# A change to a kernel

A Trainium2 kernel in Tile for eight cores. Each change is traced through the code before it is run; then its result is given, and at the end why.

## The inputs

From the reference program:

~~~python
kernel_name = 'mk_decoder_postln_d1_seqx_r4_3c8a14'
~~~

The reference program's inputs, by name, type and shape, before any split over the cores:

~~~text
x: bfloat16 [16, 128, 256]
ctx_1024: bfloat16 [16, 128, 256]
L0_attn_wq: bfloat16 [16, 256, 16]
L0_attn_bq: bfloat16 [16, 1, 16]
L0_attn_wk: bfloat16 [16, 256, 16]
L0_attn_bk: bfloat16 [16, 1, 16]
L0_attn_wv: bfloat16 [16, 256, 16]
L0_attn_bv: bfloat16 [16, 1, 16]
L0_attn_wo: bfloat16 [256, 256]
L0_attn_bo: bfloat16 [256]
L0_xattn_w: bfloat16 [256]
L0_xattn_u: bfloat16 [256]
L0_ffn_Wg: bfloat16 [8, 256]
L0_ffn_W1: bfloat16 [8, 256, 1024]
L0_ffn_b1: bfloat16 [8, 1024]
L0_ffn_W2: bfloat16 [8, 1024, 256]
L0_ffn_b2: bfloat16 [8, 256]
~~~

## The kernel

This version passes the check below.

~~~python
import math
import concourse.bass as bass
import concourse.tile as tile
from concourse import mybir
F32 = mybir.dt.float32
BF = mybir.dt.bfloat16
ALU = mybir.AluOpType
ACT = mybir.ActivationFunctionType
AX = mybir.AxisListType
P = 128
NB = 2
NE = 8
SPLIT = 3
EPS = 1e-5
def input_shard_spec():
    allc = ("core_a", "core_b", "hbm")
    return {"x": (allc, None, None), "ctx_1024": (allc, None, None)}
def kernel(tc, ins, outs):
    nc = tc.nc
    out = outs[0]
    x, ctx = ins["x"], ins["ctx_1024"]
    wq, wk, wv = ins["L0_attn_wq"], ins["L0_attn_wk"], ins["L0_attn_wv"]
    bq, bk, bv = ins["L0_attn_bq"], ins["L0_attn_bk"], ins["L0_attn_bv"]
    wo, bo = ins["L0_attn_wo"], ins["L0_attn_bo"]
    xw, xu = ins["L0_xattn_w"], ins["L0_xattn_u"]
    Wg, W1, b1, W2, b2 = (ins["L0_ffn_" + k] for k in ("Wg", "W1", "b1", "W2", "b2"))
    with (
        tc.sbuf_pool(name="const", bufs=1) as cp,
        tc.sbuf_pool(name="wts", bufs=1) as wp,
        tc.sbuf_pool(name="work", bufs=1) as sp,
        tc.sbuf_pool(name="gel", bufs=3) as gp,
        tc.psum_pool(name="ps", bufs=1) as pp,
    ):
        def psum(k, shape, dt=F32):
            return pp.tile(shape, dt, name=f"bank{k}", tag=f"bank{k}")
        def sb(shape, dt, name):
            return sp.tile(shape, dt, name=name)
        bqk_row = cp.tile([P, 2, 256], BF, name="bqk_row")
        bvo_row = cp.tile([P, 2, 256], BF, name="bvo_row")
        jt = cp.tile([P, 256], BF, name="jt")
        nhalf = cp.tile([P, 1], F32, name="nhalf")
        e0 = cp.tile([P, P], BF, name="e0")
        ident = cp.tile([P, P], BF, name="ident")
        nident = cp.tile([P, P], BF, name="nident")
        identf = cp.tile([P, P], F32, name="identf")
        for t_, v in ((ident, 1.0), (nident, -1.0), (identf, 1.0)):
            nc.gpsimd.memset(t_[:], 0.0)
            nc.gpsimd.affine_select(out=t_[:], in_=t_[:], compare_op=ALU.not_equal, fill=v,
                                    base=0, pattern=[[-1, P]], channel_multiplier=1)
        x_sb = [sb([P, 256], BF, f"x_sb{b}") for b in range(NB)]
        wq_sb, wk_sb, wv_sb = (sb([P, 16, 2, 16], BF, n) for n in ("wq_sb", "wk_sb", "wv_sb"))
        svB = sb([4, P], BF, "svB")
        ctx_sb = sb([P, NB, 256], BF, "ctx_sb")
        wo_sb = sb([P, 2, 256], BF, "wo_sb")
        w1_sb = [wp.tile([P, 2, 1024], BF, name=f"w1_{e}") for e in range(NE)]
        w2_sb = [wp.tile([P, 8, 256], BF, name=f"w2_{e}") for e in range(NE)]
        wg_sb = sb([NE, 256], BF, "wg_sb")
        b1_sb = sb([64, P], BF, "b1_sb")
        b2_sb = sb([NE, 256], BF, "b2_sb")
        def load_qkv(eng, dst, src):
            eng.dma_start(out=dst[:].rearrange("p h j e -> p h (j e)"), in_=src.rearrange("h (p j) e -> p h (j e)", j=2))
        def setup():
            nc.vector.memset(nhalf[:], -0.5)
            nc.vector.memset(bqk_row[:], 0.0)
            nc.vector.memset(jt[:], 0.0)
            nc.vector.memset(bvo_row[:], 0.0)
            nc.vector.memset(e0[:], 0.0)
            nc.vector.memset(e0[0:1, :], 1.0)
        def loads():
            nc.sync.dma_start(out=x_sb[0][:], in_=x[0])
            load_qkv(nc.scalar, wk_sb, wk)
            nc.sync.dma_start(out=bqk_row[0:1, 1, :], in_=bk.rearrange("h o e -> o (h e)"))
            load_qkv(nc.scalar, wq_sb, wq)
            nc.sync.dma_start(out=bqk_row[0:1, 0, :], in_=bq.rearrange("h o e -> o (h e)"))
            nc.sync.dma_start(out=x_sb[1][:], in_=x[1])
            load_qkv(nc.sync, wv_sb, wv)
            nc.sync.dma_start(out=bvo_row[0:1, 0, :], in_=bv.rearrange("h o e -> o (h e)"))
            nc.sync.dma_start(out=wo_sb[:], in_=wo.rearrange("(c p) i -> p c i", p=P))
            nc.sync.dma_start(out=bvo_row[0:1, 1, :], in_=bo.rearrange("(o d) -> o d", o=1))
            nc.sync.dma_start(out=ctx_sb[:], in_=ctx.rearrange("b t d -> t b d"))
            for e in range(NE):
                nc.sync.dma_start(out=w1_sb[e][:], in_=W1[e].rearrange("(k p) f -> p k f", p=P))
                if e == 0:
                    nc.sync.dma_start(out=b1_sb[:], in_=b1.rearrange("e (f p) -> (e f) p", p=P))
                    nc.sync.dma_start(out=wg_sb[:], in_=Wg[:, :])
                    nc.sync.dma_start(out=b2_sb[:], in_=b2[:, :])
                nc.sync.dma_start(out=w2_sb[e][:], in_=W2[e].rearrange("(f p) d -> p f d", p=P))
        nc.gpsimd.dma_start(out=svB[0:2, :], in_=xw.rearrange("(c p) -> c p", c=2))
        nc.gpsimd.dma_start(out=svB[2:4, :], in_=xu.rearrange("(c p) -> c p", c=2))
        mask = cp.tile([P, 2], F32, name="mask")
        warm = cp.tile([P, 1], F32, name="warm")
        ebase = cp.tile([P, NE], F32, name="ebase")
        nc.gpsimd.memset(ebase[:], math.e)
        v1 = [sb([P, 16, 17], BF, f"v1_{b}") for b in range(NB)]
        for b in range(NB):
            nc.gpsimd.memset(v1[b][:, :, 16:17], 1.0)
        tm1 = cp.tile([P, P], F32, name="tm1")
        nc.gpsimd.iota(tm1[:, 1:P], pattern=[[1, P - 1]], base=0, channel_multiplier=0,
                       allow_small_or_imprecise_dtypes=True)
        nc.gpsimd.memset(tm1[:, 0:1], 0.0)
        As = [sb([P, 2, P], BF, f"As{b}") for b in range(NB)]
        Bs = [sb([P, 2, P], BF, f"Bs{b}") for b in range(NB)]
        st = [sb([P, 9], F32, f"st{i}") for i in range(6)]
        for t_ in As + Bs:
            nc.gpsimd.memset(t_[:, :, 0:2], 0.0)
        for t_ in st:
            nc.gpsimd.memset(t_[:, 6:8], 0.0)
            nc.gpsimd.memset(t_[:, 8:9], 256 * EPS)
        def ln_stats(i, src):
            nc.vector.bn_stats(st[i][:, 0:6], src)
            return ln_aggr(i)
        def ln_aggr(i):
            mv = sb([P, 2], F32, f"mv{i}")
            nc.vector.bn_aggr(mv[:], st[i][:])
            rstd = sb([P, 1], F32, f"rstd{i}")
            nc.gpsimd.tensor_tensor(out=rstd[:], in0=mv[:, 1:2], in1=nhalf[:], op=ALU.pow)
            return mv, rstd
        def ln_apply(ms, src, dst):
            nc.vector.tensor_scalar(out=dst, in0=src, scalar1=ms[0][:, 0:1], scalar2=ms[1][:], op0=ALU.subtract, op1=ALU.mult)
        xT = [sb([P, 2, P], BF, f"xT{b}") for b in range(NB)]
        qT = [sb([P, 2, P], BF, f"qT{b}") for b in range(NB)]
        km = [sb([P, 2, 2, P], BF, f"km{b}") for b in range(NB)]
        m = [sb([P, 16], BF, f"m{b}") for b in range(NB)]
        PT = [sb([P, 4, 4, P], BF, f"PT{b}") for b in range(NB)]
        ps_s, ps_t, ps_o, ps_y, ps_x1, ps_y2, ps_x2 = {}, {}, {}, {}, {}, {}, {}
        x1, x2, lnv = {}, {}, {}
        wq_c = sb([P, 2, 256], BF, "wq_c")
        wk_c = sb([P, 2, 256], BF, "wk_c")
        def junk(n, k, w=256):
            ps = psum(k, [P, 256])
            for _ in range(n):
                nc.tensor.matmul(ps[:, 0:w], lhsT=jt[:, 0:P], rhs=jt[:, 0:w], start=True, stop=True)
        def masks():
            for par in range(2):
                nc.vector.reduce_sum(mask[:, par:par + 1], ident[:].rearrange("p (a b e) -> p b a e", b=2, e=16)[:, par], axis=AX.XY)
        def xpose(b, k):
            ps = psum(k, [P, 2, P], BF)
            for j in range(2):
                nc.tensor.transpose(ps[:, j], x_sb[b][:].rearrange("p (d j) -> p j d", j=2)[:, j], ident[:])
            (nc.scalar.copy if b else nc.vector.tensor_copy)(xT[b][:], ps[:])
        def wcopy(dst, src):
            nc.vector.tensor_copy(dst[:].rearrange("p j (h e) -> p j h e", e=16), src[:].rearrange("p h j e -> p j h e"))
        def proj(b, w_c, i, g, dst):
            gs = slice(g * P, (g + 1) * P)
            for j in range(2):
                nc.tensor.matmul(dst, lhsT=w_c[:, j, gs], rhs=xT[b][:, j], start=(j == 0), stop=False)
            nc.tensor.matmul(dst, lhsT=bqk_row[:, i, gs], rhs=e0[:], start=False, stop=True)
        def proj_q(b, k):
            ps = psum(k, [P, 2, P])
            for g in range(2):
                proj(b, wq_c, 0, g, ps[:, g])
            nc.scalar.copy(qT[b][:], ps[:])
        ps_k = {}
        def proj_k(b, g, k):
            ps_k[b, g] = psum(k, [P, P])
            proj(b, wk_c, 1, g, ps_k[b, g][:])
        def kmask(b, g, act):
            if act:
                for par in range(2):
                    nc.scalar.activation(km[b][:, par, g], ps_k[b, g][:], ACT.Copy, scale=mask[:, par:par + 1])
            else:
                nc.vector.tensor_tensor(out=km[b][:, :, g], in0=ps_k[b, g][:].unsqueeze(1).to_broadcast([P, 2, P]),
                                        in1=mask[:].unsqueeze(2).to_broadcast([P, 2, P]), op=ALU.mult)
        ps_v = {}
        def proj_v(b, k):
            ps_v[b] = psum(k, [P, 16, 16])
            for j in range(2):
                nc.tensor.matmul(ps_v[b][:], lhsT=xT[b][:, j], rhs=wv_sb[:, :, j, :], start=(j == 0), stop=False)
            nc.tensor.matmul(ps_v[b][:], lhsT=e0[:], rhs=bvo_row[:, 0].rearrange("p (h e) -> p h e", e=16), start=False, stop=True)
        def v_copy(b):
            (nc.scalar.copy if b else nc.vector.tensor_copy)(v1[b][:, :, 0:16], ps_v[b][:])
        woT = sb([P, 2, 256], BF, "woT")
        ctxT = sb([P, 2, NB, P], BF, "ctxT")
        ed = sb([P, 2, 2], F32, "ed")
        eu = sb([P, 2], F32, "eu")
        tme = sb([P, 2, P], F32, "tme")
        svT = sb([P, 4], F32, "svT")
        ps_wo = {}
        def out_weights(k):
            ps_wo[0] = psum(k, [P, 2, 256], BF)
            for c in range(2):
                for i in range(2):
                    nc.tensor.transpose(ps_wo[0][:, i, c * P:(c + 1) * P], wo_sb[:, c, i * P:(i + 1) * P], ident[:])
        def wo_copy():
            nc.scalar.copy(woT[:], ps_wo[0][:])
        def scan_weights(k):
            ps_sv = psum(k, [P, 4], BF)
            nc.tensor.transpose(ps_sv[:], svB[:], ident[:4, :4])
            nc.scalar.copy(svT[:], ps_sv[:])
        def scan_exps():
            nc.scalar.activation(eu[:], svT[:, 2:4], ACT.Exp)
            nc.scalar.activation(ed[:, 0], svT[:, 0:2], ACT.Exp, scale=-1.0)
            nc.scalar.activation(ed[:, 1], svT[:, 0:2], ACT.Exp)
            for c in range(2):
                nc.gpsimd.tensor_scalar(out=tme[:, c], in0=tm1[:], scalar1=eu[:, c:c + 1], scalar2=None, op0=ALU.mult)
        def ctx_xpose(k):
            ps_ct = psum(k, [P, 2, NB, P], BF)
            ps_wo[1] = ps_ct
            for c in range(2):
                for b in range(NB):
                    nc.tensor.transpose(ps_ct[:, c, b], ctx_sb[:, b, c * P:(c + 1) * P], ident[:])
        def ctx_copy():
            nc.vector.tensor_copy(ctxT[:], ps_wo[1][:])
        def score(b, r, k):
            rows = slice(32 * r, 32 * r + 32)
            ps_s[b, r] = psum(k, [P, 2, 2, P])
            for g in range(2):
                nc.tensor.matmul(ps_s[b, r][:, g], lhsT=qT[b][rows, g], rhs=km[b][rows, :, g], start=True, stop=True)
        def rowmax(b, r):
            nc.vector.reduce_max(m[b][:, 4 * r:4 * r + 4].rearrange("p (g h) -> p g h", g=2), ps_s[b, r][:], axis=AX.X)
        def score_t(b, r, k):
            rows = slice(32 * r, 32 * r + 32)
            ps_t[b, r] = psum(k, [P, 4, P])
            for i in range(4):
                nc.tensor.matmul(ps_t[b, r][:, i], lhsT=km[b][rows, i % 2, i // 2], rhs=qT[b][rows, i // 2],
                                 start=(i == 0), stop=False, skip_group_check=True)
        def submax(b, r, exp=True):
            for i in range(4):
                nc.tensor.matmul(ps_t[b, r][:, i], lhsT=m[b][:, 4 * r + i:4 * r + i + 1].to_broadcast([P, P]), rhs=nident[:],
                                 start=False, stop=(i == 3), skip_group_check=True)
            if exp:
                softexp(b, r)
        def softexp(b, r):
            nc.scalar.activation(PT[b][:, r], ps_t[b, r][:], ACT.Exp, scale=0.25)
        def pv(b, r, k):
            if r == 0:
                ps_o[b] = psum(k, [P, 16, 17])
            for i in range(4):
                h = 8 * (i // 2) + 2 * r + i % 2
                nc.tensor.matmul(ps_o[b][:, h], lhsT=PT[b][:, r, i], rhs=v1[b][:, h], start=True, stop=True)
        att, attT = {}, {}
        rs = {}
        def recip(b):
            rs[b] = sb([P, 16, 1], F32, f"rs{b}")
            nc.vector.reciprocal(rs[b][:], ps_o[b][:, :, 16:17])
        def normalize(b):
            att[b] = sb([P, 16, 16], BF, f"att{b}")
            nc.vector.tensor_tensor(out=att[b][:], in0=ps_o[b][:, :, 0:16], in1=rs[b][:].to_broadcast([P, 16, 16]), op=ALU.mult)
        def y_init(b, k):
            ps_y[b] = psum(k, [P, 256])
            nc.tensor.matmul(ps_y[b][:], lhsT=ident[:], rhs=x_sb[b][:], start=True, stop=False)
            nc.tensor.matmul(ps_y[b][:], lhsT=e0[:], rhs=bvo_row[:, 1], start=False, stop=False)
        def att_xpose(b, k):
            ps_at = psum(k, [P, 2, P], BF)
            for c in range(2):
                nc.tensor.transpose(ps_at[:, c], att[b][:].rearrange("p h e -> p (h e)")[:, c * P:(c + 1) * P], ident[:])
            attT[b] = sb([P, 2, P], BF, f"attT{b}")
            nc.scalar.copy(attT[b][:], ps_at[:])
        def y_proj(b):
            for c in range(2):
                nc.tensor.matmul(ps_y[b][:], lhsT=attT[b][:, c], rhs=woT[:, c], start=False, stop=(c == 1))
        def ln1_stats(b):
            lnv[b] = ln_stats(b, ps_y[b][:])
        def ln1(b):
            x1[b] = sb([P, 256], F32, f"x1_{b}")
            ln_apply(lnv[b], ps_y[b][:], x1[b][:])
        def x1_xpose(b, k):
            ps_x1[b] = psum(k, [P, 2, P])
            for c in range(2):
                nc.tensor.transpose(ps_x1[b][:, c], x1[b][:, c * P:(c + 1) * P], identf[:])
        EK, ENK, x1T, KV, T1, Y = ([sb([P, 2, P], BF, f"{n}{b}") for b in range(NB)] for n in ("EK", "ENK", "x1T", "KV", "T1_", "Y"))
        def exps(b):
            for c in range(2):
                nc.scalar.activation(ENK[b][:, c], ps_x1[b][:, c], ACT.Exp, scale=-1.0, bias=svT[:, 2 + c:3 + c])
            nc.scalar.activation(EK[b][:], ps_x1[b][:], ACT.Exp)
            nc.gpsimd.tensor_tensor(out=T1[b][:], in0=EK[b][:], in1=tme[:], op=ALU.mult)
        def x1_copy(b):
            (nc.vector.tensor_copy if b else nc.scalar.copy)(x1T[b][:], ps_x1[b][:])
        def scan(b, dst, i, src, c):
            nc.vector.tensor_tensor_scan(out=dst[b][:, c, 2:P], data0=ed[:, i, c:c + 1].to_broadcast([P, P - 2]),
                                         data1=src[b][:, c, 1:P - 1], initial=0.0, op0=ALU.mult, op1=ALU.add)
        def scan_b(b, cs=(0, 1)):
            for c in cs:
                scan(b, Bs, 1, ENK, c)
        def kv(b):
            nc.vector.tensor_tensor(out=KV[b][:], in0=EK[b][:], in1=ctxT[:, :, b], op=ALU.mult)
        def kvb(b):
            nc.vector.tensor_tensor(out=Y[b][:], in0=KV[b][:], in1=Bs[b][:], op=ALU.mult)
        def scan_a(b, cs=(0, 1)):
            for c in cs:
                scan(b, As, 0, KV, c)
        def y2_part(b, t_, k=None, last=False):
            if k is not None:
                ps_y2[b] = psum(k, [P, 2, P])
            for c in range(2):
                nc.tensor.matmul(ps_y2[b][:, c], lhsT=t_[b][:, c], rhs=ident[:], start=(k is not None and c == 0),
                                 stop=(last and c == 1), skip_group_check=True)
        def ln2_bn(b):
            nc.vector.bn_stats(st[2 + b][:, 0:6], ps_y2[b][:].rearrange("p c d -> p (c d)"))
        def ln2_aggr(b):
            lnv[b] = ln_aggr(2 + b)
        def ln2_stats(b):
            lnv[b] = ln_stats(2 + b, ps_y2[b][:].rearrange("p c d -> p (c d)"))
        def ln2(b):
            x2[b] = sb([P, 256], BF, f"x2_{b}")
            ln_apply(lnv[b], ps_y2[b][:].rearrange("p c d -> p (c d)"), x2[b][:])
        x2T = [sb([P, 2, P], BF, f"x2T{b}") for b in range(NB)]
        x2TT = sb([P, 2, NB, P], BF, "x2TT")
        def x2_xpose(b, k):
            ps = psum(k, [P, 2, P], BF)
            for c in range(2):
                nc.tensor.transpose(ps[:, c], x2[b][:, c * P:(c + 1) * P], ident[:])
            nc.vector.tensor_copy(x2TT[:, :, b], ps[:])
        wgT = sb([P, 2, NE], BF, "wgT")
        b1T = sb([P, 64], F32, "b1T")
        def ffn_weights(k):
            ps = psum(k, [P, 80], BF)
            for c in range(2):
                nc.tensor.transpose(ps[:, c * NE:(c + 1) * NE], wg_sb[:, c * P:(c + 1) * P], ident[:NE, :NE])
            nc.tensor.transpose(ps[:, 16:80], b1_sb[:], ident[:64, :64])
            nc.scalar.copy(wgT[:], ps[:, 0:16].rearrange("p (c e) -> p c e", c=2))
            nc.scalar.copy(b1T[:], ps[:, 16:80])
        G, acc, ge, GT = {}, {}, {}, {}
        def gate1(b, k):
            ps_lg = psum(k, [P, NE])
            for c in range(2):
                nc.tensor.matmul(ps_lg[:], lhsT=x2TT[:, c, b], rhs=wgT[:, c], start=(c == 0), stop=(c == 1))
            mx = sb([P, 1], F32, f"mx{b}")
            nc.vector.reduce_max(mx[:], ps_lg[:], axis=AX.X)
            lg = sb([P, NE], F32, f"lg{b}")
            nc.vector.tensor_scalar(out=lg[:], in0=ps_lg[:], scalar1=mx[:], scalar2=None, op0=ALU.subtract)
            ge[b] = sb([P, NE], F32, f"ge{b}")
            nc.gpsimd.tensor_tensor(out=ge[b][:], in0=ebase[:], in1=lg[:], op=ALU.pow)
        def gate2(b):
            gs = sb([P, 1], F32, f"gs{b}")
            nc.vector.reduce_sum(gs[:], ge[b][:], axis=AX.X)
            nc.vector.reciprocal(gs[:], gs[:])
            G[b] = sb([P, NE], F32, f"G{b}")
            nc.vector.tensor_scalar(out=G[b][:], in0=ge[b][:], scalar1=gs[:], scalar2=None, op0=ALU.mult)
        def gate3(b, k):
            ps_gt = psum(k, [NE, P])
            nc.tensor.transpose(ps_gt[:], G[b][:], identf[:])
            GT[b] = sb([NE, P], BF, f"GT{b}")
            nc.vector.tensor_copy(GT[b][:], ps_gt[:])
        def gate4(b, k):
            ps_b = psum(k, [P, 256])
            nc.tensor.matmul(ps_b[:], lhsT=GT[b][:], rhs=b2_sb[:], start=True, stop=True)
            nc.vector.tensor_tensor(out=acc[b][:], in0=ps_b[:], in1=acc[b][:], op=ALU.add)
        gel, ps_e = {}, {}
        segs = [(e, (0,)) for e in range(SPLIT)] + [(e, (0, 1)) for e in range(SPLIT, NE)] + [(e, (1,)) for e in range(SPLIT)]
        units = [(s, u) for s in range(len(segs)) for u in range(2 * len(segs[s][1]))]
        def fts(s):
            return 4 // len(segs[s][1])
        def up(i):
            s, u = units[i]
            e, bs = segs[s]
            n, w = len(bs), fts(s)
            if u == 0:
                gel[s] = gp.tile([P, 8, n, P], BF, name="gel", tag="gel")
            ps_h = psum(i % 3, [P, w, n, P])
            rhs = x2TT[:] if n == 2 else x2TT[:, :, bs[0]:bs[0] + 1]
            for f in range(w):
                ft = w * u + f
                for k in range(2):
                    nc.tensor.matmul(ps_h[:, f], lhsT=w1_sb[e][:, k, ft * P:(ft + 1) * P], rhs=rhs[:, k], start=(k == 0), stop=(k == 1))
            for f in range(w):
                ft = w * u + f
                nc.scalar.activation(gel[s][:, ft], ps_h[:, f], ACT.Gelu_apprx_tanh, bias=b1T[:, e * 8 + ft:e * 8 + ft + 1])
        def down(i):
            s, u = units[i]
            e, bs = segs[s]
            w = fts(s)
            for j, b in enumerate(bs):
                if u == 0:
                    ps_e[b] = psum(3 + 2 * b + s % 2, [P, 256])
                for ft in range(w * u, w * u + w):
                    nc.tensor.matmul(ps_e[b][:], lhsT=gel[s][:, ft, j], rhs=w2_sb[e][:, ft], start=(ft == 0), stop=(ft == 7))
            if w * u + w == 8:
                for b in bs:
                    prev = acc.get(b, x2[b])
                    if b not in acc:
                        acc[b] = sb([P, 256], F32, f"acc{b}")
                    nc.vector.scalar_tensor_tensor(out=acc[b][:], in0=ps_e[b][:], scalar=G[b][:, e:e + 1], in1=prev[:], op0=ALU.mult, op1=ALU.add)
        def finish(b, halves):
            mine = sb([P, 256], BF, f"mine{b}")
            if halves == 1:
                ms = ln_stats(4 + b, acc[b][:])
            else:
                nc.scalar.activation(warm[:], nhalf[:], ACT.Abs_reciprocal_sqrt)
                nc.vector.bn_stats(st[4 + b][:, 0:6], acc[b][:])
                ms = (sb([P, 2], F32, f"mv{4 + b}"), sb([P, 1], F32, f"rstd{4 + b}"))
                nc.vector.bn_aggr(ms[0][:], st[4 + b][:])
                nc.scalar.activation(ms[1][:], ms[0][:, 1:2], ACT.Abs_reciprocal_sqrt)
            ln_apply(ms, acc[b][:], mine[:])
            n = P // halves
            every = [sb([P, 8, 256], BF, f"every{b}_{h}") for h in range(halves)]
            for h in range(halves):
                rows = slice(h * n, (h + 1) * n)
                with tc.collective(replica_groups=[list(range(8))], shared_outs=[every[h][rows]], sems=1, stream=b + h) as cc:
                    (recv,) = cc.sems
                    cc.remote_dma_broadcast_einops(every[h][rows], mine[rows], remote_sem=recv, repeat="R p f -> S p R f")
                    cc.wait_inc(recv, 16, acquire=[every[h][rows]])
            for h in range(halves):
                rows = slice(h * n, (h + 1) * n)
                nc.sync.dma_start(out=out.rearrange("(r b) t d -> b t r d", b=NB)[b, rows], in_=every[h][rows])
        ET = mybir.EngineType
        with tc.manual_schedule(engines={ET.PE, ET.Activation, ET.DVE, ET.SP}):
            setup()
            loads()
            nc.scalar.activation(warm[:], nhalf[:], ACT.Exp)
            junk(7, 6)
            masks()
            xpose(0, 2)
            junk(5, 6)
            wcopy(wk_c, wk_sb)
            proj_k(0, 0, 1)
            proj_k(0, 1, 3)
            wcopy(wq_c, wq_sb)
            proj_q(0, 0)
            kmask(0, 0, False)
            kmask(0, 1, False)
            xpose(1, 2)
            proj_v(0, 7)
            v_copy(0)
            scan_weights(4)
            scan_exps()
            for r in range(4):
                score(0, r, r)
            for r in (0, 2, 1):
                score_t(0, r, 4 + r)
            rowmax(0, 0)
            out_weights(7)
            wo_copy()
            submax(0, 0)
            score_t(0, 3, 0)
            rowmax(0, 1)
            submax(0, 1)
            proj_q(1, 7)
            rowmax(0, 2)
            submax(0, 2)
            proj_k(1, 0, 1)
            proj_k(1, 1, 2)
            rowmax(0, 3)
            submax(0, 3)
            kmask(1, 0, False)
            kmask(1, 1, False)
            pv(0, 0, 4)
            pv(0, 1, 4)
            score(1, 0, 7)
            score(1, 1, 1)
            score(1, 2, 2)
            score(1, 3, 3)
            score_t(1, 0, 5)
            score_t(1, 1, 6)
            score_t(1, 2, 0)
            rowmax(1, 0)
            pv(0, 2, 4)
            pv(0, 3, 4)
            recip(0)
            normalize(0)
            submax(1, 0)
            rowmax(1, 1)
            att_xpose(0, 4)
            score_t(1, 3, 7)
            y_init(0, 5)
            y_proj(0)
            submax(1, 1)
            rowmax(1, 2)
            submax(1, 2)
            ln1_stats(0)
            proj_v(1, 4)
            v_copy(1)
            ctx_xpose(1)
            rowmax(1, 3)
            submax(1, 3)
            junk(3, 4)
            ln1(0)
            ctx_copy()
            x1_xpose(0, 2)
            exps(0)
            for r in range(4):
                pv(1, r, 3)
            y_init(1, 6)
            junk(4, 5)
            recip(1)
            normalize(1)
            att_xpose(1, 1)
            scan_b(0)
            x1_copy(0)
            junk(3, 5)
            y_proj(1)
            kv(0)
            kvb(0)
            y2_part(0, x1T, 0)
            y2_part(0, T1)
            y2_part(0, Y)
            ffn_weights(1)
            scan_a(0, (0,))
            ln1_stats(1)
            scan_a(0, (1,))
            junk(3, 5)
            y2_part(0, As, last=True)
            ln2_bn(0)
            ln2_aggr(0)
            ln1(1)
            junk(5, 5)
            x1_xpose(1, 7)
            exps(1)
            nc.scalar.activation(warm[:], nhalf[:], ACT.Gelu_apprx_tanh)
            junk(3, 5)
            ln2(0)
            x2_xpose(0, 3)
            gate1(0, 4)
            scan_b(1)
            kv(1)
            kvb(1)
            x1_copy(1)
            scan_a(1)
            extra = {
                3: [lambda: y2_part(1, x1T, 5), lambda: y2_part(1, T1), lambda: y2_part(1, Y), lambda: y2_part(1, As, last=True),
                    lambda: ln2_stats(1), lambda: gate2(0), lambda: ln2(1)],
                5: [lambda: gate3(0, 6), lambda: x2_xpose(1, 7)],
                6: [lambda: gate4(0, 6), lambda: gate1(1, 7)],
                8: [lambda: gate2(1)],
                9: [lambda: gate3(1, 7)],
                12: [lambda: gate4(1, 7)],
            }
            n = len(units)
            lag = 2
            done0 = 2 * SPLIT + 4 * (NE - SPLIT)
            for i in range(n + lag):
                if i < n:
                    up(i)
                for f in extra.get(i, []):
                    f()
                if i >= lag:
                    down(i - lag)
                    if i - lag == done0 - 1:
                        finish(0, 1)
            finish(1, 2)
~~~

## The check

Each version is built for the chip and then run in the instruction-level simulator with its race detector on. The run must end, and the outputs must be finite and agree with the reference within bounds. A version can fail by a data race, a semaphore race, a deadlock, NaN or inf, wrong values, a read of memory that it has not written, or a refusal by the build. The simulator fills memory that was never written with NaN and refuses most reads of bytes that still belong to an earlier tile. Tile gives a tile its slot at its first write; tiles of one tag take their slots in the order in which the code first writes them, while other ready work may be reordered; a deadlock over slots is found when the kernel is built.

## Change 1, to the kernel above

~~~diff
--- before.py
+++ after.py
@@ -10,7 +10,7 @@
 P = 128
 NB = 2
 NE = 8
-SPLIT = 3
+SPLIT = 2
 EPS = 1e-5
 def input_shard_spec():
     allc = ("core_a", "core_b", "hbm")
~~~

### Trace

1. The diff has one hunk: `SPLIT = 3` becomes `SPLIT = 2`. It feeds `segs`, `units` and `done0`. Through them it reaches `gel` (tag "gel", 3 slots), banks 0 to 6 in `up` and `down`, and the slices of `x2TT`, `G`, `acc` and `x2`. The `extra` table, keyed by literal trip numbers, is not altered.

2. Lists by hand. Before: segments 0–2 are experts 0–2 with batch 0 alone, segments 3–7 hold both batches, segments 8–10 batch 1 alone; units 6 + 20 + 6 = 32. After: segments 0–1 are experts 0–1 with `(0,)`, segments 2–7 are experts 2–7 with `(0, 1)`, segments 8–9 are experts 0–1 with `(1,)`; units 4 + 24 + 4 = 32. Each batch still meets all eight experts once. `done0` = 2·2 + 4·6 = 28, and unit 27 is the last unit of segment 7, so `finish(0, 1)` still follows batch 0's last accumulation.

3. Is `G` ready for the early `down` calls? `down(1)` runs at i = 3 and closes segment 0, using `G[0]`. Within that trip the order is `up(3)`, the extras including `gate2(0)`, then `down(1)`, so `G[0]` exists. For batch 1 the first closing is now `down(7)` at i = 9; `gate2(1)` is in extra 8. `gate4(0, 6)` at i = 6 finds `acc[0]` made at i = 3, and `gate4(1, 7)` at i = 12 finds `acc[1]` made at i = 9. These all close.

4. Banks: segment 2 is now the first with batch 1, so `down(4)` at i = 6 takes bank 3 + 2·1 + 0 = 5. `ps_y2[1]` held bank 5 from extra 3, and its last reader, `ln2(1)`, is also in extra 3, issued before. Bank 6 serves `gate3(0, 6)` and `gate4(0, 6)` at trips 5 and 6; segment 3's batch 1 takes it at `down(8)`, i = 10. The order of first writes runs forward, so no cycle over slots forms.

5. `gel`: three slots; at i = 4 segment 2 opens while segment 1 is still being drained by `down(2)` and `down(3)`. Segment 0 was closed at i = 3. At most two or three are live, which fits.

6. Does `up` see both halves of `x2TT`? The line is `rhs = x2TT[:] if n == 2 else x2TT[:, :, bs[0]:bs[0] + 1]`. Trips 0 to 3 belong to segments 0 and 1, n = 1, and read batch 0 only, written by `x2_xpose(0, 3)` before the loop. Trip 4 is unit (2, 0): n = 2, so `rhs[:, k]` spans `x2TT[:, k, 0:2, :]`.

7. The writer of batch 1's half is `nc.vector.tensor_copy(x2TT[:, :, b], ps[:])` in `x2_xpose(1, 7)`, which stands in `extra[5]`. Trip 5 calls `up(5)` before its extras. So `up(4)` and `up(5)` are both written ahead of that copy. With three solo segments the first two-batch unit was 6, one trip after extra 5; now it is 4.

8. Could the schedule place the copy first? The block is `tc.manual_schedule` over PE and DVE, and dependencies follow the code's order: the later copy becomes a write after read against `up(4)`, which makes the copy wait for the matmuls. The Trainium skill (TensorE page) states that MATMULs start and complete in program order, and the transpose that feeds the copy is itself a PE instruction behind `up(4)` and `up(5)`. The copy cannot come first on any schedule.

9. What do the bytes hold? `x2TT` is made by `sb` in pool "work", bufs 1, under its own name, with no memset. Its batch 1 half has no earlier write. The matmuls of `up(4)` therefore read 128 never-written columns per k. The simulator fills those with NaN.

10. Forecast: the access that decides is `rhs=x2TT[:]` at trip 4, certain on every schedule. It is ordered against the later copy, so a race is not the form. The first event is the read of unwritten SBUF. Read of never-written memory ranks first, NaN second.

Verdict before the run: it reads memory that it has not written, or goes out of bounds (chance of passing: 3 in 100).

### Result

The version read memory that it had not written, or went out of bounds.

~~~text
concourse.bass_interp.WorkerFailure: Worker process crashed during simulation: 1 (exit code 1), 2 (exit code 1), 3 (exit code 1), 4 (exit code 1), 5 (exit code 1), 6 (exit code 1), 7 (exit code 1), 8 (exit code 1)
Worker 1 raised RuntimeError: Attempt to read data for sbuf tensor x2TT_227 (id: 87) accessed memory that's partially uninitialized
(The other workers' errors are in this exception's `raised`, and on stderr.)
~~~

## Trying a fix

Steps 6, 7 and 9 found this fault: the message's `x2TT` is the tensor whose batch 1 half `up(4)` reads, "partially uninitialized" because only `x2_xpose(0, 3)` has run. With `SPLIT = 2` and the order of `units` kept, a repair must place `x2_xpose(1, 7)` between `ln2(1)` and `up(4)`, which is the end of `extra[3]`.

~~~diff
--- before.py
+++ after.py
@@ -509,6 +509,6 @@
             extra = {
                 3: [lambda: y2_part(1, x1T, 5), lambda: y2_part(1, T1), lambda: y2_part(1, Y), lambda: y2_part(1, As, last=True),
-                    lambda: ln2_stats(1), lambda: gate2(0), lambda: ln2(1)],
-                5: [lambda: gate3(0, 6), lambda: x2_xpose(1, 7)],
+                    lambda: ln2_stats(1), lambda: gate2(0), lambda: ln2(1), lambda: x2_xpose(1, 7)],
+                5: [lambda: gate3(0, 6)],
                 6: [lambda: gate4(0, 6), lambda: gate1(1, 7)],
                 8: [lambda: gate2(1)],
~~~

Both halves of `x2TT` are now written before `up(4)`. The transpose waits for `ln2(1)`, whose inputs all stand earlier in the code, so no cycle forms. Bank 7 was last read by `exps(1)` and `x1_copy(1)`, before the loop, and `gate1(1, 7)` takes it only at trip 6. Batch 1's gate and accumulator still precede `down(7)` and `gate4(1, 7)` respectively. A second hidden fault is a small risk. Chance of passing: 94 in 100.

The patched version passed the check.

The run confirms that moving `x2_xpose(1, 7)` into `extra[3]` closes the refused read with `SPLIT = 2` intact; the patched version was not run on a chip. The patch cures the fault. On PE, `down(1)` now stands behind the transposes that wait for `ln2(1)`. The `extra` keys remain literal, so a smaller `SPLIT` would need them checked again.

## Why change 1 failed

The check's statement gives the rule: a version fails by a read of memory that it has not written. Dependencies follow the code's order, so a write placed later cannot supply an earlier read. Before the change, `SPLIT = 3` made unit 6 the first two-batch unit, one trip after the copy in `extra[5]`.

By the code, a chip (not run) would be harmed: the matmuls would use whatever bytes lie in that half, and expert 2's first four `ft` tiles for batch 1 would be wrong in `acc[1]`.

The trace in hindsight. The forecast was right. Steps 6 and 7 decided it, and step 8 closed the escape.

The result settles step 10's ranking: the read was refused before any NaN was reported. The patched version passed with the gate extras at their old trips, in line with step 3.

To carry over. When a constant moves the trip at which a loop starts using a wider slice, compare that trip with the literal trip number of the code that writes the added part, counting the order inside the trip as well.
